# A change to a kernel

A Trainium2 kernel in Tile. Each change is traced through the code before it is run; then its result is given, and at the end why.

## The kernel

This version passes the check below. Parts that the changes do not touch are left out, as marked.

~~~python
from contextlib import ExitStack
import concourse.bass as bass
import concourse.tile as tile
from concourse import mybir
from concourse.bass import ts
from concourse.masks import make_identity
from concourse._compat import with_exitstack
F32 = mybir.dt.float32
AF = mybir.ActivationFunctionType
ALU = mybir.AluOpType
AX = mybir.AxisListType
PSUM = bass.MemoryType.PSUM
DRAM = bass.MemoryType.DRAM
P = 128
T = 512
NB = T // P
EPS = 1e-5
NORM_MIN = 1e-12
TOP_K = 6
BIG = 1610612736.0
I32 = mybir.dt.int32
PAD = -1.2345678e33
GONE = -3.0e38
def alive(gen):
    try:
        next(gen)
    except StopIteration:
        return False
    return True
def rounds(k):
    for _ in range(k):
        yield
def beside(gens, gap):
    gens, going, wait = list(gens), [], 0
    while gens or going:
        going = [g for g in going if alive(g)]
        if gens and wait <= 0:
            g = gens.pop(0)
            wait = gap
            if alive(g):
                going.append(g)
        wait -= 1
        if gens or going:
            yield
# ... lines 45 to 65 left out
):
    nc = tc.nc
    L, D = x.shape
    KD = D // P
    DI = w_dt_t.shape[0]
    M = DI // P
    G = M // 2
    NS = a_log.shape[1]
    TAPS = w_conv.shape[1]
    H = TAPS - 1
    SIZES = [T // 2] + [T] * (L // T - 1) + [T // 2]
    NC = len(SIZES)
    AT = [sum(SIZES[:c]) for c in range(NC)]
    E = router_t.shape[1]
    IS = sh_gate_t.shape[1]
    NSH = IS // P
    ID = D
    WT = D + 1
    RW = WT + E
    LANES = 3
    AHEAD = 2
    BANKS = 3
    SLOTS = (L - SIZES[-1]) * TOP_K // P + E - 1
    SLOTS += SLOTS % 2
    DUMMY = float(SLOTS * P)
    QC = -(-SLOTS // P)
    full = [max(0, (AT[c + 1] * TOP_K // P - (E - 1)) // 2 * 2) for c in range(NC - 1)]
    full[NC - 2] = SLOTS
    def blocks(c):
        return SIZES[c] // P
    const = ctx.enter_context(tc.tile_pool(name="const", bufs=1))
    stat = ctx.enter_context(tc.tile_pool(name="stat", bufs=1))
    q1 = ctx.enter_context(tc.tile_pool(name="q1", bufs=1))
    q2 = ctx.enter_context(tc.tile_pool(name="q2", bufs=2))
    dram = ctx.enter_context(tc.tile_pool(name="dram", bufs=2, space=DRAM))
    dr1 = ctx.enter_context(tc.tile_pool(name="dr1", bufs=1, space=DRAM))
    ps_m = ctx.enter_context(tc.tile_pool(name="ps_m", bufs=BANKS, space=PSUM))
    ctx.enter_context(tc.manual_schedule())
    held = [0]
    def room():
        while held[0] >= BANKS:
            yield
    def bank(name):
        held[0] += 1
        return ps_m.tile([P, T], F32, tag="mm", name=name)
    def free():
        held[0] -= 1
    threads = []
    def step():
        threads[:] = [g for g in threads if alive(g)]
    def drain(*gens):
        while any(g in threads for g in gens):
            step()
    ident = const.tile([P, P], F32, tag="ident", name="ident")
    make_identity(nc, ident)
    def normalize(rows, name):
        n = len(rows)
        mv = stat.tile([P, 16, 2], F32, tag="mv", name=f"mv_{name}", bufs=2)[:, :n]
        for b, row in enumerate(rows):
            st = stat.tile([P, 6], F32, tag="bn", name=f"bn_{name}_{b}", bufs=2)
            nc.vector.bn_stats(st, row)
            nc.vector.bn_aggr(mv[:, b, :], st)
        rstd = stat.tile([P, 16], F32, tag="rstd", name=f"rstd_{name}", bufs=2)[:, :n]
        nc.vector.tensor_scalar_add(rstd, mv[:, :, 1], EPS)
        yield
        nc.scalar.activation(rstd, rstd, AF.Sqrt)
        yield
        nc.vector.reciprocal(rstd, rstd)
        shift = stat.tile([P, 16], F32, tag="shift", name=f"shift_{name}", bufs=2)[:, :n]
        nc.vector.scalar_tensor_tensor(
            shift, mv[:, :, 0], -1.0, rstd, ALU.mult, ALU.mult
        )
        yield
        for b, row in enumerate(rows):
            nc.scalar.activation(
                row, row, AF.Identity, bias=shift[:, b : b + 1], scale=rstd[:, b : b + 1]
            )
    def load_expert_constants():
        nc.sync.dma_start(rw, router_t.rearrange("(k p) e -> p k e", p=P))
        nc.sync.dma_start(sbias, score_bias.partition_broadcast(P))
        nc.sync.dma_start(sg_w, sh_gate_t.rearrange("(k p) i -> p k i", p=P))
        nc.sync.dma_start(su_w, sh_up_t.rearrange("(k p) i -> p k i", p=P))
        nc.sync.dma_start(sd_w, sh_down_t.rearrange("(k p) d -> p k d", p=P))
        nc.vector.tensor_scalar_mul(sd_w, sd_w, 0.5)
    rw = const.tile([P, KD, E], F32, tag="rw", name="rw")
    sbias = const.tile([P, E], F32, tag="sbias", name="sbias")
    sg_w = const.tile([P, KD, IS], F32, tag="sg_w", name="sg_w")
    su_w = const.tile([P, KD, IS], F32, tag="su_w", name="su_w")
    sd_w = const.tile([P, NSH, D], F32, tag="sd_w", name="sd_w")
    ones = const.tile([P, P], F32, tag="ones", name="ones")
    nc.vector.memset(ones, 1.0)
    upto = const.tile([P, P], F32, tag="upto", name="upto")
# ... lines 158 to 161 left out
    rows_i = const.tile([P, L // P + 1], I32, tag="rows_i", name="rows_i")
    nc.gpsimd.iota(rows_i, pattern=[[P, L // P + 1]], base=0, channel_multiplier=1)
    place_i = const.tile([P, QC], I32, tag="place_i", name="place_i")
    nc.gpsimd.iota(place_i, pattern=[[P * P, QC]], base=0, channel_multiplier=P)
    place = const.tile([P, QC], F32, tag="place", name="place")
    nc.vector.tensor_copy(place, place_i)
    expert_i = const.tile([P, E], I32, tag="expert_i", name="expert_i")
    nc.gpsimd.iota(expert_i, pattern=[[1, E]], base=0, channel_multiplier=0)
    expert_no = const.tile([P, E], F32, tag="expert_no", name="expert_no")
    nc.vector.tensor_copy(expert_no, expert_i)
    rows_f = const.tile([P, L // P + 1], F32, tag="rows_f", name="rows_f")
    nc.vector.tensor_copy(rows_f, rows_i)
    blank = const.tile([P, RW], F32, tag="blank", name="blank")
    nc.vector.memset(blank, 0.0)
    nc.vector.tensor_copy(blank[:, ID : ID + 1], rows_f[:, L // P : L // P + 1])
    run = const.tile([P, E], F32, tag="run", name="run")
    given = const.tile([P, E], F32, tag="given", name="given")
    done = const.tile([P, E], F32, tag="done", name="done")
    opened = const.tile([P, E], F32, tag="opened", name="opened")
    total = const.tile([P, 2], F32, tag="total", name="total")
    lst = const.tile([P, 2, QC], F32, tag="lst", name="lst")
    for t in (run, given, done, opened, total, lst):
        nc.vector.memset(t, 0.0)
    xs = dr1.tile([(SLOTS + 1) * P, RW], F32, tag="xs", name="xs")
    acc = [dr1.tile([L + P, D], F32, tag=f"acc{i}", name=f"acc_{i}") for i in range(LANES)]
    def bound(c):
        return AT[c + 1] * TOP_K // P + E - 1 if c < NC - 2 else SLOTS + 1
    cleared_for = []
    def blanked(lo, hi, c):
        for j in range(lo, hi, 4):
            k = min(j + 4, hi)
            i = nc.sync.dma_start(
                xs[j * P : k * P, :].rearrange("(j p) f -> p j f", p=P),
                blank.unsqueeze(1).to_broadcast([P, k - j, RW]),
            )
            for v in puts + reads:
                tc.declare_no_dep(i.ins, v, reason="tiles not begun")
            cleared_for.append((c, i.ins))
            yield
    def cleared():
        for i in range(LANES):
            for lo in range(0 if i else L, L + P, T):
                hi = min(lo + T, L + P)
                nc.sync.dma_start(
                    acc[i][lo:hi, :].rearrange("(j p) f -> p j f", p=P),
                    blank[:, :D].unsqueeze(1).to_broadcast([P, (hi - lo) // P, D]),
                )
                yield
    row_of, x1T_of, hms_of, puts_of = {}, {}, {}, {}
    z_done, copied, turned_out = set(), set(), set()
    puts, reads, adds = [], [], []
    def prepare(c):
        nb, Tc = blocks(c), SIZES[c]
        row = row_of[c]
        x1T = q1.tile([P, KD, T], F32, tag="x1T", name=f"x1T_{c}")
        prob = stat.tile([P, NB, E], F32, tag="prob", name=f"prob_{c}")[:, :nb]
        mask = stat.tile([P, NB, E], F32, tag="mask", name=f"mask_{c}")[:, :nb]
        hms = []
        x1T_of[c], hms_of[c] = x1T, hms
        def turned(k):
            yield from room()
            pt = bank(f"pt_{c}_{k}")
            for b in range(nb):
                nc.tensor.transpose(pt[:, ts(b, P)], row[:, b, ts(k, P)], ident)
            yield
            nc.scalar.copy(x1T[:, k, :Tc], pt[:, :Tc])
            free()
        yield from beside([turned(k) for k in range(KD)], 1)
# ... lines 230 to 244 left out
        mx = stat.tile([P, NB], F32, tag="mx", name=f"mx_{c}")[:, :nb]
# ... lines 246 to 251 left out
        sm = stat.tile([P, NB], F32, tag="sm", name=f"sm_{c}")[:, :nb]
# ... lines 253 to 255 left out
        score = stat.tile([P, NB, E + 2], F32, tag="score", name=f"score_{c}")[:, :nb]
        left = stat.tile([P, NB, E + 2], F32, tag="left", name=f"left_{c}")[:, :nb]
        top = stat.tile([P, NB, 8], F32, tag="top", name=f"top_{c}")[:, :nb]
# ... lines 259 to 270 left out
        sm = stat.tile([P, NB], F32, tag="psm", name=f"psm_{c}")[:, :nb]
# ... lines 272 to 274 left out
        nc.vector.tensor_mul(
            row[:, :nb, WT:RW], prob, sm.unsqueeze(2).to_broadcast([P, nb, E])
        )
        if c < NC - 1:
            yield from ranked(c, mask)
        def shared(i):
            yield from room()
            pg = bank(f"spg_{c}_{i}")
            for k in range(KD):
                nc.tensor.matmul(
                    pg[:, :Tc], sg_w[:, k, ts(i, P)], x1T[:, k, :Tc],
                    start=(k == 0), stop=(k == KD - 1),
                )
            yield
            gt = q1.tile([P, T], F32, tag="sg", name=f"sg_{c}_{i}")[:, :Tc]
            nc.scalar.activation(gt, pg[:, :Tc], AF.Tanh, scale=0.5)
            yield
            hm = q2.tile([P, T], F32, tag="shm", name=f"shm_{c}_{i}")[:, :Tc]
            nc.vector.scalar_tensor_tensor(hm, gt, 1.0, pg[:, :Tc], ALU.add, ALU.mult)
            free()
            yield from room()
            pu = bank(f"spu_{c}_{i}")
            for k in range(KD):
                nc.tensor.matmul(
                    pu[:, :Tc], su_w[:, k, ts(i, P)], x1T[:, k, :Tc],
                    start=(k == 0), stop=(k == KD - 1),
                )
            yield
            yield
            nc.vector.tensor_mul(hm, hm, pu[:, :Tc])
            free()
            hms.append(hm)
        for i in range(NSH):
            yield from shared(i)
        if c == NC - 1:
            return
        for h in range(nb // 2):
            yield
            yield from room()
            po = bank(f"spo_{c}_{h}").rearrange("p (b d) -> p b d", d=D)
            for b in range(2):
# ... lines 316 to 322 left out
            base = q1.tile([P, 2, D], F32, tag="base", name=f"base_{c}_{h}")
# ... lines 324 to 332 left out
    def ranked(c, mask):
        nb = blocks(c)
        at = stat.tile([P, NB, 8], I32, tag="at", name=f"at_{c}")[:, :nb]
        def sm_tile(what, shape=None):
            return stat.tile(shape or [P, E], F32, tag=what, name=f"{what}_{c}")
        before = sm_tile("before", [P, NB, E])[:, :nb]
# ... lines 339 to 356 left out
        up, down = sm_tile("up"), sm_tile("down")
        half = (P - 1) / 2.0
        nc.vector.tensor_scalar(up, pc, half, BIG, ALU.add, ALU.add)
        nc.vector.tensor_scalar_add(up, up, -BIG)
        if c < NC - 2:
            nc.vector.tensor_scalar(down, pc, -half, BIG, ALU.add, ALU.add)
            nc.vector.tensor_scalar_add(down, down, -BIG)
        else:
            nc.vector.tensor_copy(down, up)
        new, end, start = sm_tile("new"), sm_tile("end"), sm_tile("start")
# ... lines 367 to 378 left out
        def wide(t):
            return t.unsqueeze(1).to_broadcast([P, nb, E])
# ... lines 381 to 392 left out
        part, fin = sm_tile("part"), sm_tile("fin")
# ... lines 394 to 400 left out
        base, first = sm_tile("base_e"), sm_tile("first")
# ... lines 402 to 419 left out
        def wide_q(t):
            return t.unsqueeze(1).to_broadcast([P, QC, E])
# ... lines 422 to 428 left out
        li = stat.tile([P, 2, QC], I32, tag="li", name=f"li_{c}")
# ... lines 430 to 442 left out
        order = dram.tile([2, QC * P], I32, tag="order", name=f"order_{c}")
# ... lines 444 to 446 left out
    def copies(c, at):
        row, n = row_of[c], 0
        for b in range(blocks(c)):
            for k in range(TOP_K):
# ... lines 451 to 454 left out
                i = nc.gpsimd.indirect_dma_start(
                    out=xs,
                    out_offset=bass.IndirectOffsetOnAxis(ap=at[:, b, k : k + 1], axis=0),
                    in_=row[:, b, :],
                    in_offset=None,
                )
# ... lines 461 to 471 left out
    def behind_puts(ins, c):
# ... lines 473 to 479 left out
        for name in puts_of[c]:
            tc.add_manual_dep(
# ... lines 482 to 485 left out
    def loaded(c, j, weights):
# ... lines 487 to 500 left out
        xt = q2.tile([P, 2, D + 1], F32, tag="xt", name=f"xt_{j}", bufs=3)
        wt = q2.tile([P, 2], F32, tag="wt", name=f"wt_{j}", bufs=8)
        gu, dn = [], []
        for i in range(2):
# ... lines 505 to 515 left out
            t = weights.tile([P, KD, 2 * P], F32, tag="gu", name=f"gu_{j + i}", bufs=6)
# ... lines 517 to 520 left out
            t = weights.tile([P, D], F32, tag="dn", name=f"dn_{j + i}", bufs=8)
            nc.sync.dma_start(t, down_t[bass.ds(e, 1), :, :].rearrange("o p d -> p (o d)"))
            dn.append(t)
        return xt, wt, gu, dn
    def turned_rows(j, xt):
        yield from room()
        pt = bank(f"pt_{j}")
        pt4 = pt.rearrange("p (i k t) -> p i k t", i=2, k=KD)
        for i in range(2):
            for k in range(KD):
                nc.tensor.transpose(pt4[:, i, k, :], xt[:, i, ts(k, P)], ident)
        yield
        xT = q2.tile([P, 2, KD, P], F32, tag="xsT", name=f"xsT_{j}")
        nc.scalar.copy(xT.rearrange("p i k t -> p (i k t)"), pt)
        free()
        no = q2.tile([P, 2], I32, tag="no", name=f"no_{j}", bufs=8)
        nc.scalar.copy(no, xt[:, :, D])
        turned_out.add(j)
        yield
        return xT, no
    def added(j, po, wt, no):
        yt = q2.tile([P, 2, D], F32, tag="yt", name=f"yt_{j}")
        for i in range(2):
            nc.scalar.mul(yt[:, i, :], po[:, i, :], wt[:, i : i + 1])
        free()
        yield
        for i in range(2):
            yield
            a = nc.gpsimd.indirect_dma_start(
                out=acc[(j + i) % LANES],
                out_offset=bass.IndirectOffsetOnAxis(ap=no[:, i : i + 1], axis=0),
                in_=yt[:, i, :],
                in_offset=None,
                compute_op=ALU.add,
            )
            adds.append(a.ins)
    def pair(j, xt, wt, gu, dn):
        xT, no = yield from turned_rows(j, xt)
        yield from room()
        pg = bank(f"pg_{j}").rearrange("p (h i t) -> p h i t", h=2, i=2)
        for h in range(2):
            for i in range(2):
                for k in range(KD):
                    nc.tensor.matmul(
                        pg[:, h, i, :], gu[i][:, k, ts(h, P)], xT[:, i, k, :],
                        start=(k == 0), stop=(k == KD - 1),
                    )
        yield
        gt = q2.tile([P, 2, P], F32, tag="gt", name=f"gt_{j}")
        nc.scalar.activation(gt, pg[:, 0, :, :], AF.Tanh, scale=0.5)
        yield
        hm = q2.tile([P, 2, P], F32, tag="hm", name=f"hm_{j}")
        nc.vector.scalar_tensor_tensor(gt, gt, 1.0, pg[:, 0, :, :], ALU.add, ALU.mult)
        nc.vector.tensor_mul(hm, gt, pg[:, 1, :, :])
        free()
        yield
        yield from room()
        po = bank(f"po_{j}").rearrange("p (i d) -> p i d", i=2)
        for i in range(2):
            nc.tensor.matmul(po[:, i, :], hm[:, i, :], dn[i], start=True, stop=True)
        yield
        yield from added(j, po, wt, no)
    def tiles(c, gap, js, weights, one):
        while c not in copied:
            yield
        if c == NC - 2:
            yield from rounds(4)
        st, going = {}, []
        for i in range(len(js) + AHEAD if js else 0):
            while i > 2 and i < len(js) and js[i - 3] not in turned_out:
                yield
            if i < len(js):
                st[i] = loaded(c, js[i], weights)
            k = i - AHEAD
            if 0 <= k < len(js):
                g = one(js[k], *st.pop(k))
                going.append(g)
                threads.append(g)
            yield from rounds(gap)
        while any(g in threads for g in going):
            yield
    def stage(c):
        return list(range(full[c - 1] if c else 0, full[c], 2))
    EARLY = 8
    with ExitStack() as c1:
        wp = c1.enter_context(tc.tile_pool(name="w1", bufs=1))
        p1 = c1.enter_context(tc.tile_pool(name="p1", bufs=1))
        p2 = c1.enter_context(tc.tile_pool(name="p2", bufs=2))
        p3 = c1.enter_context(tc.tile_pool(name="p3", bufs=3))
        qw = c1.enter_context(tc.tile_pool(name="qw", bufs=6))
        ps_y = c1.enter_context(tc.tile_pool(name="ps_y", bufs=1, space=PSUM))
        ps_a = c1.enter_context(tc.tile_pool(name="ps_a", bufs=3, space=PSUM))
        x_in = {}
        def load_x(c):
            t = p1.tile([P, NB, D], F32, tag="x", name=f"x_{c}")[:, : blocks(c)]
            nc.sync.dma_start(
                t, x[AT[c] : AT[c] + SIZES[c], :].rearrange("(b p) d -> p b d", p=P)
            )
            x_in[c] = t
        wcv = wp.tile([P, M, TAPS], F32, tag="wcv", name="wcv")
        nc.scalar.dma_start(wcv, w_conv.rearrange("(m p) k -> p m k", p=P))
        load_x(0)
        w_in = wp.tile([P, KD, 2 * DI], F32, tag="w_in", name="w_in")
        w_in_v = w_in_t.rearrange("(k p) o -> p k o", p=P)
        nc.sync.dma_start(w_in[:, :, :DI], w_in_v[:, :, :DI])
        bcv = wp.tile([P, M], F32, tag="bcv", name="bcv")
        bdt = wp.tile([P, M], F32, tag="bdt", name="bdt")
# ... lines 628 to 630 left out
        aneg = wp.tile([P, M, NS], F32, tag="aneg", name="aneg")
        nc.scalar.dma_start(aneg, a_log.rearrange("(m p) n -> p m n", p=P))
        w_bc = wp.tile([P, M, 2 * NS], F32, tag="w_bc", name="w_bc")
        nc.sync.dma_start(w_bc, w_bc_t.rearrange("(k p) o -> p k o", p=P))
        w_dt = wp.tile([P, M, DI], F32, tag="w_dt", name="w_dt")
        nc.sync.dma_start(w_dt, w_dt_t.rearrange("(k p) o -> p k o", p=P))
        nc.sync.dma_start(w_in[:, :, DI:], w_in_v[:, :, DI:])
        w_out = wp.tile([P, M, D], F32, tag="w_out", name="w_out")
        nc.sync.dma_start(w_out, w_out_t.rearrange("(k p) o -> p k o", p=P))
        taps = wp.tile([P, M, TAPS, P], F32, tag="taps", name="taps")
# ... lines 641 to 643 left out
        xin = wp.tile([P, M, H + T], F32, tag="xin", name="xin")
        nc.vector.memset(xin[:, :, :H], 0.0)
        hlast = wp.tile([P, NS, M], F32, tag="hlast", name="hlast")
# ... lines 647 to 650 left out
        def front(c, gap):
            nb, Tc = blocks(c), SIZES[c]
            xT = p2.tile([P, KD, T], F32, tag="xT", name=f"xT_{c}")
            xT_of[c] = xT
            def turned(k):
                yield from room()
                pt = bank(f"pxt_{c}_{k}")
                for b in range(nb):
                    nc.tensor.transpose(pt[:, ts(b, P)], x_in[c][:, b, ts(k, P)], ident)
                yield
                nc.scalar.copy(xT[:, k, :Tc], pt[:, :Tc])
                free()
# ... lines 663 to 669 left out
            u = p2.tile([P, M, T], F32, tag="u", name=f"u_{c}")[:, :, :Tc]
# ... lines 671 to 710 left out
            bc = p2.tile([2 * NS, T], F32, tag="bc", name=f"bc_{c}", bufs=1)[:, :Tc]
            nc.scalar.copy(bc, pb[: 2 * NS, :])
            free()
            dt = p2.tile([P, M, T], F32, tag="dt", name=f"dt_{c}")[:, :, :Tc]
            e = p1.tile([P, M, T], F32, tag="e", name=f"e_{c}")[:, :, :Tc]
            dt_of[c] = dt
            def stepped(m):
# ... lines 718 to 730 left out
                w = q1.tile([P, T], F32, tag="sg", name=f"w_{c}_{m}")[:, :Tc]
# ... lines 732 to 738 left out
            bcd = dram.tile([2 * NS, T], F32, tag="bcd", name=f"bcd_{c}")[:, :Tc]
# ... lines 740 to 749 left out
        def gate(c):
            while c - 1 not in z_done and c:
                yield
            z = p1.tile([P, NB, DI], F32, tag="z", name=f"z_{c}")[:, : blocks(c)]
            z_of[c] = z
            def projected(b):
                yield from room()
                pz = bank(f"pz_{c}_{b}")
                for k in range(KD):
                    nc.tensor.matmul(
                        pz, xT_of[c][:, k, ts(b, P)], w_in[:, k, DI:],
                        start=(k == 0), stop=(k == KD - 1),
                    )
                yield
                nc.scalar.copy(z[:, b, :], pz)
                free()
            yield from beside([projected(b) for b in range(blocks(c))], 2)
        def last_gate():
            yield from gate(NC - 1)
            yield
            nc.scalar.activation(z_of[NC - 1], z_of[NC - 1], AF.Silu)
            gated.add(NC - 1)
        def tail(c):
            nb = blocks(c)
            row = q1.tile([P, NB, RW], F32, tag="row", name=f"row_{c}")
            row_of[c] = row
            nc.sync.dma_start(
                row[:, :nb, :D],
                x[AT[c] : AT[c] + SIZES[c], :].rearrange("(b p) d -> p b d", p=P),
            )
            while (c, G - 1) not in multiplied:
                yield
            z = z_of[c]
            def turned(b, gts):
                yield from room()
                pg = bank(f"pgt_{c}_{b}")
                for k in range(M):
                    nc.tensor.transpose(pg[:, ts(k, P)], z[:, b, ts(k, P)], ident)
                yield
                gt = q2.tile([P, T], F32, tag="shm", name=f"gyt_{c}_{b}")
                nc.scalar.copy(gt, pg)
                free()
                gts[b] = gt
            for h in range(nb // 2):
                gts = {}
                yield from beside([turned(b, gts) for b in (2 * h, 2 * h + 1)], 1)
                yield
                yield from room()
                po = bank(f"px1_{c}_{h}").rearrange("p (b d) -> p b d", d=D)
                for b in range(2):
                    for k in range(M):
                        nc.tensor.matmul(
                            po[:, b, :], gts[2 * h + b][:, ts(k, P)], w_out[:, k, :],
                            start=(k == 0), stop=(k == M - 1),
                        )
                if h == nb // 2 - 1:
                    z_done.add(c)
                yield
                yield
                part = row[:, 2 * h : 2 * h + 2, :D]
                nc.vector.tensor_add(part, po, part)
                free()
            yield from normalize([row[:, b, :D] for b in range(nb)], f"a{c}")
            yield
            yield from prepare(c)
# ... lines 815 to 818 left out
        PER = G * NS * 2
        def load_bc(s, which):
            if s >= len(units) // 2:
                return
            c, g, n, _ = units[2 * s]
            t = p3.tile(
                [P, T], F32, tag="bc"[which] + "b", name=f"{'bc'[which]}b_{c}_{g}_{n}"
            )[:, : SIZES[c]]
            nc.sync.dma_start(
                t, bcd_of[c][2 * n + which : 2 * n + which + 1, :].partition_broadcast(P)
            )
            (c_of if which else b_of)[s] = t
        def du_at(q):
            if q >= len(units):
                return
            c, g, n, i = units[q]
            du = p3.tile([P, T], F32, tag="du", name=f"du_{q}", bufs=6)[:, : SIZES[c]]
            nc.gpsimd.tensor_mul(du, u_of[c][:, 2 * g + i, :], b_of[q // 2])
            du_of[q] = du
        def exp_at(q):
            if q >= len(units):
                return
            c, g, n, i = units[q]
            m = 2 * g + i
            h = ps_a.tile([P, T], F32, tag="h", name=f"h_{q}")[:, : SIZES[c]]
            nc.scalar.activation(
                h, dt_of[c][:, m, :], AF.Exp, scale=aneg[:, m, n : n + 1]
            )
            h_of[q] = h
        def keep(q):
            c, g, n, i = units[q]
            if c + 1 < NC:
                m = 2 * g + i
                nc.scalar.copy(hlast[:, n, m : m + 1], h_of[q][:, SIZES[c] - 1 : SIZES[c]])
        pending, multiplied = [], set()
        def summed(q):
            c, g, n, i = units[q]
            nb = blocks(c)
            if n == 0 and i == 0:
                y_of[c, g] = [
                    ps_y.tile([P, 2, DI // G], F32, tag=f"y{h}", name=f"y_{c}_{g}_{h}")
                    for h in range(nb // 2)
                ]
            hc = hc_of.pop(q)
            for b in range(nb):
                nc.tensor.matmul(
                    y_of[c, g][b // 2][:, b % 2, ts(i, P)], hc[:, ts(b, P)], ident,
                    start=(n == 0 and i == 0 and b % 2 == 0),
                    stop=(n == NS - 1 and i == 1 and b % 2 == 1),
                    is_transpose=True,
                )
        def multiply(c, g):
            assert c in gated
            for h, y in enumerate(y_of.pop((c, g))):
                part = z_of[c][:, 2 * h : 2 * h + 2, ts(g, DI // G)]
                nc.vector.tensor_mul(part, y, part)
            multiplied.add((c, g))
        pt = bank("warm")
        for _ in range(8):
# ... lines 878 to 880 left out
        first = front(0, 1)
        blanks = blanked(0, bound(0), 0)
        threads.append(first)
        while first in threads:
# ... lines 885 to 900 left out
        for q, (c, g, n, i) in enumerate(units):
            if q % PER == 0:
# ... lines 903 to 909 left out
                if c + 1 < NC:
                    mains.append(front(c + 1, 3))
                else:
                    mains.append(last_gate())
                if 0 < c < NC - 1:
                    ahead = blanked(bound(c - 1), bound(c), c)
                if 2 <= c:
                    late = tiles(c - 2, 4, stage(c - 2), qw, pair)
                    threads.append(late)
                if c == NC - 1:
                    early = tiles(NC - 2, 3, stage(NC - 2)[:EARLY], qw, pair)
                    threads.append(early)
                threads.extend(mains)
            if q % 4 == 0 and 0 < c < NC - 1:
                alive(ahead)
# ... lines 925 to 937 left out
            hc = p3.tile([P, T], F32, tag="hc", name=f"hc_{q}", bufs=6)[:, : SIZES[c]]
# ... lines 939 to 949 left out
            step()
            if q % PER == PER - 6:
                drain(*mains)
            if q % PER == PER - 1 and 0 < c < NC - 1:
                assert not alive(ahead)
        while pending:
            summed(pending.pop(0))
        step()
        multiply(NC - 1, G - 1)
        last_tail = tail(NC - 1)
        threads.append(last_tail)
        drain(last_tail, late, early)
    fw = ctx.enter_context(tc.tile_pool(name="fw", bufs=1))
    f2 = ctx.enter_context(tc.tile_pool(name="f2", bufs=2))
    f3 = ctx.enter_context(tc.tile_pool(name="f3", bufs=3))
    ps_o = ctx.enter_context(tc.tile_pool(name="ps_o", bufs=1, space=PSUM))
    ps_g = ctx.enter_context(tc.tile_pool(name="ps_g", bufs=3, space=PSUM))
    EG = 4
    last = NC - 1
    nb, Tc = blocks(last), SIZES[last]
    row, x1T, hms = row_of[last], x1T_of[last], hms_of[last]
    sums = [ps_o.tile([P, T], F32, tag=f"o{b}", name=f"o_{b}")[:, :D] for b in range(nb)]
    GU = KD * 2 * P
    wall = fw.tile([P, E, GU + D], F32, tag="wall", name="wall")
    def pair_of(j, xt, wt, es, _):
        xT, no = yield from turned_rows(j, xt)
        yield from room()
        pg = bank(f"pg_{j}").rearrange("p (i h t) -> p i h t", h=2, i=2)
        for i in range(2):
            for k in range(KD):
                w = wall[:, bass.ds(es[i], 1), ts(k, 2 * P)].rearrange("p o i -> p (o i)")
                nc.tensor.matmul(
                    pg[:, i].rearrange("p h t -> p (h t)"), xT[:, i, k, :], w,
                    start=(k == 0), stop=(k == KD - 1),
                )
        yield
        gt = f3.tile([P, 2, P], F32, tag="gtr", name=f"gt_{j}")
        nc.scalar.activation(gt, pg[:, :, 0, :], AF.Tanh, scale=0.5)
        yield
        nc.vector.scalar_tensor_tensor(gt, gt, 1.0, pg[:, :, 0, :], ALU.add, ALU.mult)
        nc.vector.tensor_mul(gt, gt, pg[:, :, 1, :])
        free()
        yield
        yield from room()
        pt = bank(f"pht_{j}")
        for i in range(2):
            nc.tensor.transpose(pt[:, ts(i, P)], gt[:, i, :], ident)
        yield
        hT = f3.tile([P, 2, P], F32, tag="hT", name=f"hT_{j}")
        nc.scalar.copy(hT.rearrange("p i t -> p (i t)"), pt[:, : 2 * P])
        free()
        yield
        yield from room()
        po = bank(f"po_{j}").rearrange("p (i d) -> p i d", i=2)
        for i in range(2):
            w = wall[:, bass.ds(es[i], 1), GU:].rearrange("p o i -> p (o i)")
            nc.tensor.matmul(po[:, i, :], hT[:, i, :], w, start=True, stop=True)
        yield
        yield from added(j, po, wt, no)
    columns, through = {}, []
    def weights():
        yield from room()
        pw = bank("pw")
        for b in range(nb):
            nc.tensor.transpose(pw[:E, ts(b, P)], row[:, b, WT:RW], ident)
        yield
        ct = f2.tile([E, T], F32, tag="ct", name="ct", bufs=1)[:, :Tc]
        nc.scalar.copy(ct, pw[:E, :Tc])
        free()
        yield
        cd = dram.tile([E, T], F32, tag="cd", name="cd", bufs=1)[:, :Tc]
        nc.sync.dma_start(cd, ct)
        yield
        for e in range(0, E, EG):
            while e >= 3 * EG and e - 2 * EG - 1 not in done_with:
                yield
            cb = f2.tile([P, EG, T // 2], F32, tag="cb", name=f"cb_{e}", bufs=3)
            nc.sync.dma_start(cb, cd[e : e + EG, :].partition_broadcast(P))
            for i in range(EG):
                columns[e + i] = cb[:, i, :]
            yield
    def second(hm, w, first, final):
        for b in range(nb):
            nc.tensor.matmul(sums[b], hm[:, ts(b, P)], w, start=first, stop=final)
    def expert(e):
        while e not in columns:
            yield
        yield from room()
        pg = ps_g.tile([P, T], F32, tag="g", name=f"pg_all_{e}")[:, :Tc]
        pu = bank(f"pu_all_{e}")[:, :Tc]
        for h, p in enumerate((pg, pu)):
            for k in range(KD):
                nc.tensor.matmul(
                    p, wall[:, e, (2 * k + h) * P : (2 * k + h + 1) * P], x1T[:, k, :Tc],
                    start=(k == 0), stop=(k == KD - 1),
                )
        yield
        g = f3.tile([P, Tc], F32, tag="g", name=f"g_all_{e}")
        nc.scalar.activation(g, pg, AF.Tanh, scale=0.5)
        yield
        nc.vector.scalar_tensor_tensor(g, g, 1.0, pg, ALU.add, ALU.mult)
        nc.vector.tensor_mul(g, g, columns[e])
        hm = f3.tile([P, Tc], F32, tag="hm", name=f"hm_all_{e}")
        nc.vector.tensor_mul(hm, g, pu)
        free()
        done_with.add(e)
        yield
        through.append(e)
        second(hm, wall[:, e, GU:], False, len(through) == E)
    def walls():
        for e in range(E):
            nc.sync.dma_start(
                wall[:, e, :GU].rearrange("p (k i) -> p k i", k=KD),
                gate_up_t[e].rearrange("(k p) i -> p k i", p=P),
            )
            nc.sync.dma_start(wall[:, e, GU:], down_t[e])
            if e % 2:
                yield
        stored.append(True)
    def dense():
        for i in range(NSH):
            second(hms[i], sd_w[:, i, :], i == 0, False)
        for e in range(E):
            g = expert(e)
            threads.append(g)
            yield from rounds(2)
            while HALF <= e + 1 and rest in threads:
                yield
        while g in threads:
            yield
        yield
        o = f2.tile([P, nb, D], F32, tag="last", name="out_last", bufs=1)
        for b in range(nb):
            nc.vector.tensor_add(o[:, b, :], sums[b], row[:, b, :D])
        yield from normalize([o[:, b, :] for b in range(nb)], f"f{last}")
        yield
        nc.sync.dma_start(
            out[AT[last] :, :].rearrange("(b p) d -> p b d", p=P), o
        )
    def finish(cs):
        while rest in threads:
            yield
        loads = []
        for c in cs:
            t = [
                f2.tile([P, NB, D], F32, tag=f"out{i}", name=f"out_{c}_{i}")
                for i in range(LANES)
            ]
            for i in range(LANES):
                nc.sync.dma_start(
                    t[i][:, : blocks(c)],
                    acc[i][AT[c] : AT[c] + SIZES[c], :].rearrange("(b p) d -> p b d", p=P),
                )
            loads.append(t)
            yield
        rows = []
        for c, t in zip(cs, loads):
            yield
            a = t[0][:, : blocks(c)]
            for b in t[1:]:
                nc.vector.tensor_add(a, a, b[:, : blocks(c)])
            rows += [a[:, b, :] for b in range(blocks(c))]
        yield from normalize(rows, f"f{cs[0]}")
        yield
        for c, t in zip(cs, loads):
            nc.sync.dma_start(
                out[AT[c] : AT[c] + SIZES[c], :].rearrange("(b p) d -> p b d", p=P),
                t[0][:, : blocks(c)],
            )
    def finishes():
        for lo in range(0, last, 2):
            yield from finish(list(range(lo, min(lo + 2, last))))
    def last_tiles():
        while not stored:
            yield
        yield from tiles(NC - 2, 3, stage(NC - 2)[EARLY:], None, pair_of)
    stored, done_with = [], set()
    HALF = 14
    rest = last_tiles()
    threads += [walls(), weights(), dense(), rest, finishes()]
    while threads:
        step()
def kernel(**inputs):
    import numpy as np
    import concourse.bacc as _bacc
    import concourse.tile as _tile
    from concourse import mybir as _mybir
    from concourse.bass_utils import run_bass_kernel_spmd as _run
    a = {k: np.asarray(v) for k, v in inputs.items()}
    x = a["L0_attn_x"]
    w_bc = np.stack([a["L0_attn_W_B"], a["L0_attn_W_C"]], axis=1)
    w_bc = w_bc.reshape(-1, w_bc.shape[-1])
    ins = {
        "x": x.reshape(-1, x.shape[-1]),
        "w_in_t": a["L0_attn_W_in"].T,
        "w_conv": a["L0_attn_W_conv"][:, 0, :],
        "b_conv": a["L0_attn_b_conv"],
        "w_dt_t": a["L0_attn_W_dt"].T,
        "b_dt": a["L0_attn_b_dt"],
        "w_bc_t": w_bc.T,
        "a_log": a["L0_attn_A_log"],
        "w_out_t": a["L0_attn_W_out"].T,
        "router_t": a["L0_ffn_router_weight"].T,
        "score_bias": a["L0_ffn_e_score_bias"],
        "gate_up_t": a["L0_ffn_gate_up_proj"].transpose(0, 2, 1),
        "down_t": a["L0_ffn_down_proj"].transpose(0, 2, 1),
        "sh_gate_t": a["L0_ffn_shared_gate_w"].T,
        "sh_up_t": a["L0_ffn_shared_up_w"].T,
        "sh_down_t": a["L0_ffn_shared_down_w"].T,
    }
    nc = _bacc.Bacc("TRN2", target_bir_lowering=False, num_devices=1)
    arrays, args = {}, []
    for name, v in ins.items():
        v = np.ascontiguousarray(v)
        arrays[f"in_{name}_dram"] = v
        args.append(
            nc.dram_tensor(
                f"in_{name}_dram", v.shape, _mybir.dt.from_np(v.dtype), kind="ExternalInput"
            ).ap()
        )
    shape = ins["x"].shape
    args.append(
        nc.dram_tensor(
            "out_0_dram", shape, _mybir.dt.from_np(np.dtype("float32")), kind="ExternalOutput"
        ).ap()
    )
    with _tile.TileContext(nc) as tc:
        kernel_body(tc, *args)
    r = _run(nc, [arrays], core_ids=[0])
    return r.results[0]["out_0_dram"].reshape(x.shape)
~~~

## The check

Each version is built for the chip and then run in the instruction-level simulator with its race detector on. The run must end, and the outputs must be finite and agree with the reference within bounds. A version can fail by a data race, a semaphore race, a deadlock, NaN or inf, wrong values, a read of memory that it has not written, or a refusal by the build. The simulator fills memory that was never written with NaN and refuses most reads of bytes that still belong to an earlier tile. Tile gives a tile its slot at its first write; tiles of one tag take their slots in the order in which the code first writes them, while other ready work may be reordered; a deadlock over slots is found when the kernel is built.

## Change 1, to the kernel above

~~~diff
--- before.py
+++ after.py
@@ -75,22 +75,23 @@
     H = TAPS - 1
     SIZES = [T // 2] + [T] * (L // T - 1) + [T // 2]
     NC = len(SIZES)
-    AT = [sum(SIZES[:c]) for c in range(NC)]
+    AT = [sum(SIZES[:c]) for c in range(NC + 1)]
     E = router_t.shape[1]
     IS = sh_gate_t.shape[1]
     NSH = IS // P
     ID = D
     WT = D + 1
     RW = WT + E
-    LANES = 3
+    LANES = 4
     AHEAD = 2
     BANKS = 3
-    SLOTS = (L - SIZES[-1]) * TOP_K // P + E - 1
+    MORE = 5
+    SLOTS = L * TOP_K // P + E - 1
     SLOTS += SLOTS % 2
     DUMMY = float(SLOTS * P)
     QC = -(-SLOTS // P)
-    full = [max(0, (AT[c + 1] * TOP_K // P - (E - 1)) // 2 * 2) for c in range(NC - 1)]
-    full[NC - 2] = SLOTS
+    full = [max(0, (AT[c + 1] * TOP_K // P - (E - 1)) // 2 * 2) for c in range(NC)]
+    full[NC - 1] = SLOTS
     def blocks(c):
         return SIZES[c] // P
     const = ctx.enter_context(tc.tile_pool(name="const", bufs=1))
@@ -101,15 +102,24 @@
     dr1 = ctx.enter_context(tc.tile_pool(name="dr1", bufs=1, space=DRAM))
     ps_m = ctx.enter_context(tc.tile_pool(name="ps_m", bufs=BANKS, space=PSUM))
     ctx.enter_context(tc.manual_schedule())
-    held = [0]
+    held, turn = [0], [0]
+    pools = [ps_m] * BANKS
     def room():
-        while held[0] >= BANKS:
+        while held[0] >= len(pools):
             yield
     def bank(name):
         held[0] += 1
-        return ps_m.tile([P, T], F32, tag="mm", name=name)
+        turn[0] += 1
+        return pools[turn[0] % len(pools)].tile([P, T], F32, tag="mm", name=name)
     def free():
         held[0] -= 1
+    live = {}
+    def take(tag, n):
+        while live.get(tag, 0) >= n:
+            yield
+        live[tag] = live.get(tag, 0) + 1
+    def give(tag):
+        live[tag] -= 1
     threads = []
     def step():
         threads[:] = [g for g in threads if alive(g)]
@@ -185,7 +195,7 @@
     xs = dr1.tile([(SLOTS + 1) * P, RW], F32, tag="xs", name="xs")
     acc = [dr1.tile([L + P, D], F32, tag=f"acc{i}", name=f"acc_{i}") for i in range(LANES)]
     def bound(c):
-        return AT[c + 1] * TOP_K // P + E - 1 if c < NC - 2 else SLOTS + 1
+        return AT[c + 1] * TOP_K // P + E - 1 if c < NC - 1 else SLOTS + 1
     cleared_for = []
     def blanked(lo, hi, c):
         for j in range(lo, hi, 4):
@@ -275,8 +285,7 @@
         nc.vector.tensor_mul(
             row[:, :nb, WT:RW], prob, sm.unsqueeze(2).to_broadcast([P, nb, E])
         )
-        if c < NC - 1:
-            yield from ranked(c, mask)
+        yield from ranked(c, mask)
         def shared(i):
             yield from room()
             pg = bank(f"spg_{c}_{i}")
@@ -306,8 +315,6 @@
             hms.append(hm)
         for i in range(NSH):
             yield from shared(i)
-        if c == NC - 1:
-            return
         for h in range(nb // 2):
             yield
             yield from room()
@@ -358,7 +365,7 @@
         half = (P - 1) / 2.0
         nc.vector.tensor_scalar(up, pc, half, BIG, ALU.add, ALU.add)
         nc.vector.tensor_scalar_add(up, up, -BIG)
-        if c < NC - 2:
+        if c < NC - 1:
             nc.vector.tensor_scalar(down, pc, -half, BIG, ALU.add, ALU.add)
             nc.vector.tensor_scalar_add(down, down, -BIG)
         else:
@@ -523,6 +530,7 @@
             dn.append(t)
         return xt, wt, gu, dn
     def turned_rows(j, xt):
+        yield from take("xsT", 2)
         yield from room()
         pt = bank(f"pt_{j}")
         pt4 = pt.rearrange("p (i k t) -> p i k t", i=2, k=KD)
@@ -538,7 +546,8 @@
         turned_out.add(j)
         yield
         return xT, no
-    def added(j, po, wt, no):
+    def added(j, po, wt, no, lane):
+        yield from take("yt", 2)
         yt = q2.tile([P, 2, D], F32, tag="yt", name=f"yt_{j}")
         for i in range(2):
             nc.scalar.mul(yt[:, i, :], po[:, i, :], wt[:, i : i + 1])
@@ -547,13 +556,14 @@
         for i in range(2):
             yield
             a = nc.gpsimd.indirect_dma_start(
-                out=acc[(j + i) % LANES],
+                out=acc[lane + (j + i) % 2],
                 out_offset=bass.IndirectOffsetOnAxis(ap=no[:, i : i + 1], axis=0),
                 in_=yt[:, i, :],
                 in_offset=None,
                 compute_op=ALU.add,
             )
             adds.append(a.ins)
+        give("yt")
     def pair(j, xt, wt, gu, dn):
         xT, no = yield from turned_rows(j, xt)
         yield from room()
@@ -565,6 +575,8 @@
                         pg[:, h, i, :], gu[i][:, k, ts(h, P)], xT[:, i, k, :],
                         start=(k == 0), stop=(k == KD - 1),
                     )
+        give("xsT")
+        yield from take("hm", 2)
         yield
         gt = q2.tile([P, 2, P], F32, tag="gt", name=f"gt_{j}")
         nc.scalar.activation(gt, pg[:, 0, :, :], AF.Tanh, scale=0.5)
@@ -578,15 +590,19 @@
         po = bank(f"po_{j}").rearrange("p (i d) -> p i d", i=2)
         for i in range(2):
             nc.tensor.matmul(po[:, i, :], hm[:, i, :], dn[i], start=True, stop=True)
-        yield
-        yield from added(j, po, wt, no)
+        give("hm")
+        give("dn")
+        yield
+        yield from added(j, po, wt, no, 0)
     def tiles(c, gap, js, weights, one):
         while c not in copied:
             yield
-        if c == NC - 2:
+        if c >= NC - 2:
             yield from rounds(4)
         st, going = {}, []
         for i in range(len(js) + AHEAD if js else 0):
+            if i < len(js) and weights is not None:
+                yield from take("dn", 4)
             while i > 2 and i < len(js) and js[i - 3] not in turned_out:
                 yield
             if i < len(js):
@@ -601,13 +617,12 @@
             yield
     def stage(c):
         return list(range(full[c - 1] if c else 0, full[c], 2))
-    EARLY = 8
+    qw = ctx.enter_context(tc.tile_pool(name="qw", bufs=6))
     with ExitStack() as c1:
         wp = c1.enter_context(tc.tile_pool(name="w1", bufs=1))
         p1 = c1.enter_context(tc.tile_pool(name="p1", bufs=1))
         p2 = c1.enter_context(tc.tile_pool(name="p2", bufs=2))
         p3 = c1.enter_context(tc.tile_pool(name="p3", bufs=3))
-        qw = c1.enter_context(tc.tile_pool(name="qw", bufs=6))
         ps_y = c1.enter_context(tc.tile_pool(name="ps_y", bufs=1, space=PSUM))
         ps_a = c1.enter_context(tc.tile_pool(name="ps_a", bufs=3, space=PSUM))
         x_in = {}
@@ -917,7 +932,7 @@
                     late = tiles(c - 2, 4, stage(c - 2), qw, pair)
                     threads.append(late)
                 if c == NC - 1:
-                    early = tiles(NC - 2, 3, stage(NC - 2)[:EARLY], qw, pair)
+                    early = tiles(NC - 2, 3, stage(NC - 2), qw, pair)
                     threads.append(early)
                 threads.extend(mains)
             if q % 4 == 0 and 0 < c < NC - 1:
@@ -958,19 +973,14 @@
         multiply(NC - 1, G - 1)
         last_tail = tail(NC - 1)
         threads.append(last_tail)
-        drain(last_tail, late, early)
+        while NC - 1 not in z_done or late in threads:
+            step()
     fw = ctx.enter_context(tc.tile_pool(name="fw", bufs=1))
-    f2 = ctx.enter_context(tc.tile_pool(name="f2", bufs=2))
     f3 = ctx.enter_context(tc.tile_pool(name="f3", bufs=3))
-    ps_o = ctx.enter_context(tc.tile_pool(name="ps_o", bufs=1, space=PSUM))
-    ps_g = ctx.enter_context(tc.tile_pool(name="ps_g", bufs=3, space=PSUM))
-    EG = 4
-    last = NC - 1
-    nb, Tc = blocks(last), SIZES[last]
-    row, x1T, hms = row_of[last], x1T_of[last], hms_of[last]
-    sums = [ps_o.tile([P, T], F32, tag=f"o{b}", name=f"o_{b}")[:, :D] for b in range(nb)]
+    pools += [ctx.enter_context(tc.tile_pool(name="ps_n", bufs=MORE, space=PSUM))] * MORE
     GU = KD * 2 * P
     wall = fw.tile([P, E, GU + D], F32, tag="wall", name="wall")
+    sums = fw.tile([P, L // P, D], F32, tag="sums", name="sums")
     def pair_of(j, xt, wt, es, _):
         xT, no = yield from turned_rows(j, xt)
         yield from room()
@@ -982,6 +992,7 @@
                     pg[:, i].rearrange("p h t -> p (h t)"), xT[:, i, k, :], w,
                     start=(k == 0), stop=(k == KD - 1),
                 )
+        give("xsT")
         yield
         gt = f3.tile([P, 2, P], F32, tag="gtr", name=f"gt_{j}")
         nc.scalar.activation(gt, pg[:, :, 0, :], AF.Tanh, scale=0.5)
@@ -1005,57 +1016,7 @@
             w = wall[:, bass.ds(es[i], 1), GU:].rearrange("p o i -> p (o i)")
             nc.tensor.matmul(po[:, i, :], hT[:, i, :], w, start=True, stop=True)
         yield
-        yield from added(j, po, wt, no)
-    columns, through = {}, []
-    def weights():
-        yield from room()
-        pw = bank("pw")
-        for b in range(nb):
-            nc.tensor.transpose(pw[:E, ts(b, P)], row[:, b, WT:RW], ident)
-        yield
-        ct = f2.tile([E, T], F32, tag="ct", name="ct", bufs=1)[:, :Tc]
-        nc.scalar.copy(ct, pw[:E, :Tc])
-        free()
-        yield
-        cd = dram.tile([E, T], F32, tag="cd", name="cd", bufs=1)[:, :Tc]
-        nc.sync.dma_start(cd, ct)
-        yield
-        for e in range(0, E, EG):
-            while e >= 3 * EG and e - 2 * EG - 1 not in done_with:
-                yield
-            cb = f2.tile([P, EG, T // 2], F32, tag="cb", name=f"cb_{e}", bufs=3)
-            nc.sync.dma_start(cb, cd[e : e + EG, :].partition_broadcast(P))
-            for i in range(EG):
-                columns[e + i] = cb[:, i, :]
-            yield
-    def second(hm, w, first, final):
-        for b in range(nb):
-            nc.tensor.matmul(sums[b], hm[:, ts(b, P)], w, start=first, stop=final)
-    def expert(e):
-        while e not in columns:
-            yield
-        yield from room()
-        pg = ps_g.tile([P, T], F32, tag="g", name=f"pg_all_{e}")[:, :Tc]
-        pu = bank(f"pu_all_{e}")[:, :Tc]
-        for h, p in enumerate((pg, pu)):
-            for k in range(KD):
-                nc.tensor.matmul(
-                    p, wall[:, e, (2 * k + h) * P : (2 * k + h + 1) * P], x1T[:, k, :Tc],
-                    start=(k == 0), stop=(k == KD - 1),
-                )
-        yield
-        g = f3.tile([P, Tc], F32, tag="g", name=f"g_all_{e}")
-        nc.scalar.activation(g, pg, AF.Tanh, scale=0.5)
-        yield
-        nc.vector.scalar_tensor_tensor(g, g, 1.0, pg, ALU.add, ALU.mult)
-        nc.vector.tensor_mul(g, g, columns[e])
-        hm = f3.tile([P, Tc], F32, tag="hm", name=f"hm_all_{e}")
-        nc.vector.tensor_mul(hm, g, pu)
-        free()
-        done_with.add(e)
-        yield
-        through.append(e)
-        second(hm, wall[:, e, GU:], False, len(through) == E)
+        yield from added(j, po, wt, no, 2)
     def walls():
         for e in range(E):
             nc.sync.dma_start(
@@ -1066,67 +1027,41 @@
             if e % 2:
                 yield
         stored.append(True)
-    def dense():
-        for i in range(NSH):
-            second(hms[i], sd_w[:, i, :], i == 0, False)
-        for e in range(E):
-            g = expert(e)
-            threads.append(g)
-            yield from rounds(2)
-            while HALF <= e + 1 and rest in threads:
-                yield
-        while g in threads:
-            yield
-        yield
-        o = f2.tile([P, nb, D], F32, tag="last", name="out_last", bufs=1)
-        for b in range(nb):
-            nc.vector.tensor_add(o[:, b, :], sums[b], row[:, b, :D])
-        yield from normalize([o[:, b, :] for b in range(nb)], f"f{last}")
-        yield
-        nc.sync.dma_start(
-            out[AT[last] :, :].rearrange("(b p) d -> p b d", p=P), o
-        )
-    def finish(cs):
-        while rest in threads:
-            yield
-        loads = []
-        for c in cs:
-            t = [
-                f2.tile([P, NB, D], F32, tag=f"out{i}", name=f"out_{c}_{i}")
-                for i in range(LANES)
-            ]
-            for i in range(LANES):
-                nc.sync.dma_start(
-                    t[i][:, : blocks(c)],
-                    acc[i][AT[c] : AT[c] + SIZES[c], :].rearrange("(b p) d -> p b d", p=P),
-                )
-            loads.append(t)
-            yield
-        rows = []
-        for c, t in zip(cs, loads):
-            yield
-            a = t[0][:, : blocks(c)]
-            for b in t[1:]:
-                nc.vector.tensor_add(a, a, b[:, : blocks(c)])
-            rows += [a[:, b, :] for b in range(blocks(c))]
-        yield from normalize(rows, f"f{cs[0]}")
-        yield
-        for c, t in zip(cs, loads):
-            nc.sync.dma_start(
-                out[AT[c] : AT[c] + SIZES[c], :].rearrange("(b p) d -> p b d", p=P),
-                t[0][:, : blocks(c)],
-            )
+    FEW, MANY = 2, 4
+    def rows_of(t, b, n):
+        return t[b * P : (b + n) * P, :].rearrange("(b p) d -> p b d", p=P)
+    def halfway():
+        while early in threads or last_tail in threads:
+            yield
+        for b in range(0, L // P, FEW):
+            other = qw.tile([P, FEW, D], F32, tag="gu", name=f"other_{b}")
+            nc.sync.dma_start(sums[:, b : b + FEW, :], rows_of(acc[0], b, FEW))
+            nc.sync.dma_start(other, rows_of(acc[1], b, FEW))
+            yield from rounds(6)
+            nc.vector.tensor_add(sums[:, b : b + FEW, :], sums[:, b : b + FEW, :], other)
+    def finish(b):
+        part = wall[:, b : b + MANY, :].rearrange("p e i -> p (e i)")
+        part = part[:, : 2 * MANY * D].rearrange("p (l b d) -> p l b d", l=2, d=D)
+        for i in range(2):
+            nc.sync.dma_start(part[:, i], rows_of(acc[2 + i], b, MANY))
+        yield
+        whole = sums[:, b : b + MANY, :]
+        for i in range(2):
+            nc.vector.tensor_add(whole, whole, part[:, i])
+        yield from normalize([sums[:, b + i, :] for i in range(MANY)], f"f{b}")
+        yield
+        nc.sync.dma_start(rows_of(out, b, MANY), whole)
     def finishes():
-        for lo in range(0, last, 2):
-            yield from finish(list(range(lo, min(lo + 2, last))))
+        while rest in threads or half in threads:
+            yield
+        yield from beside([finish(b) for b in range(0, L // P, MANY)], 1)
     def last_tiles():
         while not stored:
             yield
-        yield from tiles(NC - 2, 3, stage(NC - 2)[EARLY:], None, pair_of)
-    stored, done_with = [], set()
-    HALF = 14
-    rest = last_tiles()
-    threads += [walls(), weights(), dense(), rest, finishes()]
+        yield from tiles(NC - 1, 3, stage(NC - 1), None, pair_of)
+    stored = []
+    rest, half = last_tiles(), halfway()
+    threads += [walls(), rest, half, finishes()]
     while threads:
         step()
 def kernel(**inputs):
~~~

### Trace

1. The diff, hunk by hunk.
- Sizes: `AT` gains an entry; `LANES` goes 3 to 4; `SLOTS` now counts all of `L`; `full` has NC entries, the last being `SLOTS`.
- `bank`/`room`: a list `pools` replaces the single pool; `take`/`give` counters are added.
- `bound`: the `SLOTS + 1` case moves from `c >= NC - 2` to `c >= NC - 1`.
- `prepare`: the last chunk now also runs `ranked` and stores `base`. `ranked` rounds `down` differently until the last chunk.
- `turned_rows`, `added`, `pair`, `tiles`: counters on tags xsT, yt, hm, dn; `added` takes a lane.
- `qw` moves to the outer stack. `early` takes all of stage NC-2. The drain at the end of c1 becomes a wait on `z_done` and `late`.
- After c1: ps_o, ps_g and f2 go, and ps_n (5 banks) and `sums` come. The dense path goes; `halfway` and a new `finish` come.

2. Shapes. `bank(...).rearrange("p (b d) -> p b d", d=D)` with two blocks in 512 columns, also filled as `i=2, k=KD` blocks of 128, gives D = 256 and KD = 2. L and E are not printed. For worked numbers take L = 2048 and E = 16: SIZES = 256, 512, 512, 512, 256, NC = 5, AT = 0, 256, 768, 1280, 1792, 2048. Now SLOTS = 96 + 15 = 111, rounded to 112, and `xs` has 113 blocks. QC = 1. The findings below must hold for other values too.

3. PSUM. Inside c1: ps_m 3, ps_y with y0 and y1 2, ps_a 3, eight in all. After c1: ps_m 3 and ps_n 5, eight of 8 banks. The ceiling holds.

4. Does anything still emitted after c1 closes use a c1 tile? The wait is `while NC - 1 not in z_done or late in threads`. In `tail`, `z_done.add(c)` stands after the last matmuls that read `w_out`; what follows there uses `po`, `row`, `normalize` and `prepare`, whose visible tiles come from const, stat, q1, q2, dram, dr1, ps_m and ps_n. `early` uses `qw`, now in the outer stack. The visible lines close this; parts of `prepare` are left out.

5. Can the counters stall Python for ever? A pair takes dn on load and gives it after the `po` matmuls, so at most four pairs stand between. Two may hold hm; at most two others can sit on a `pg` bank at `take("hm", 2)`. With three banks, one bank is left for a `po`, apart from short users that free by themselves. The `po` holder at `take("yt", 2)` waits on threads that only need more steps, since `give("yt")` follows two plain yields. No stall appears.

6. `bank` picks `pools[turn[0] % len(pools)]`. With eight entries, turns 0, 1, 2 modulo 8 fall in ps_m and the rest in ps_n. Could a fourth live tile fall in ps_m while `held` is below 8? It needs a bank held while eight later ones are allocated. Such a write would wait for a release, and a cycle needs that release to depend on work behind the write. Holds are a few yields long, but a wait on hm or yt stretches one. This is possible but not established.

7. Lanes. `acc[lane + (j + i) % 2]` uses lanes 0, 1 for `pair` and 2, 3 for `pair_of`; stages start even, so j + i alternates. `cleared` zeroes lanes 1 to 3 over all rows and lane 0 from L up; lane 0 below L gets `base`, now for every chunk. It now has 16 yields instead of 11 at the numbers above. The lines driving `cleared` are left out, so whether it finishes cannot be seen.

8. Blanking of `xs`. Rows that no token fills must be zeroed, with the discard row number in column ID, by `blanked`. The visible calls are `blanks = blanked(0, bound(0), 0)` and, inside the unit loop, `if 0 < c < NC - 1: ahead = blanked(bound(c - 1), bound(c), c)`. Neither is changed. Trips at the example numbers: c = 0 covers 0 to 27; c = 1 covers 27 to 51; c = 2 covers 51 to 75; c = 3 covers 75 to bound(3).

9. In the old code bound(NC-2) was `SLOTS + 1`, so the c = 3 trip reached the end, dummy block included. Now bound(3) = 1792 * 6 / 128 + 15 = 99. The last piece, 99 to bound(4) = 113, would need a call with c = 4. The guard `c < NC - 1` excludes it, both where `ahead` is made and where it is stepped (`if q % 4 == 0 and 0 < c < NC - 1`). Could an omitted line make the call? No hunk touches one, and the old coverage already ended at `SLOTS + 1` with c = NC-2. So blocks 99 to 112 of `xs` are never blanked. In general the gap is bound(NC-2) to SLOTS, never empty: at least the last chunk's 256 * 6 / 128 = 12 blocks, plus the dummy.

10. Are those blocks read? `stage(NC - 1)` is `range(full[3], 112, 2)`, with full[3] = (84 - 15) // 2 * 2 = 68, and `pair_of` runs on every one. Only the indirect puts of `copies` can fill blocks of `xs` past 98, and they write one row per token and choice. An expert's last opened block is partial unless its rows just fill it; blocks that never open exist too, since SLOTS is the upper bound (111 plus rounding). `DUMMY = float(SLOTS * P)` names block 112 as the stand-in row start for unused places. With 112 places for at most 111 blocks, at least one list entry has no block of its own. The code of `loaded` and of the list is partly left out, but whether an unused entry points at its own place or at DUMMY, both lie in the unblanked range.

11. What follows: the loads of `xt` read rows of `xs` that were never written, NaN in the simulator. `turned_rows` transposes `xt`, and `nc.scalar.copy(no, xt[:, :, D])` takes the row index of the scatter-add from its column `D`. The gate weight in `wt` is presumably loaded from the same rows, in lines left out. Before, blanked rows gave zero and a discard row past L.

12. Remaining places. `wall` reused in `finish`: four entries hold 4 * 768 = 3072 elements, and 2 * 4 * 256 = 2048 are used; it is emitted only once `rest` has left `threads`, so no later emission reads weights there. `finish` over b = 0, 4, 8, 12 stays inside E = 16. `halfway` uses tag gu at [P, 2, 256], the same size as the weights. `beside` staggers four normalizes over two slots per stat tag; the third waits for the first one's ScalarE pass, whose VectorE inputs were issued earlier, so no cycle shows.

13. Weighing. The unblanked tail of `xs` is met on every schedule, because the last stage statically covers it. Possible slot trouble (step 6) is weaker. The simulator's NaN fill should surface as NaN in the rows of `xs` that are loaded. A report naming an unwritten read or an out-of-range index is the near alternative. The forecast is a NaN failure.

Verdict before the run: it produces NaN or inf (chance of passing: 4 in 100).

### Result

The version produced NaN or inf.

~~~text
NonfiniteError: xs_117 has 32896 nan elements, 100%
~~~

## Trying a fix

Step 9 found it: no call blanks `bound(NC - 2)` to `SLOTS + 1`. The message's 32896 is 128 × 257, one `xs` block of `D + 1` columns, and 100% NaN fits a block without puts. All three guards on `ahead` must admit the last chunk.

~~~diff
--- before.py
+++ after.py
@@ -927,5 +927,5 @@
                 else:
                     mains.append(last_gate())
-                if 0 < c < NC - 1:
+                if 0 < c:
                     ahead = blanked(bound(c - 1), bound(c), c)
                 if 2 <= c:
@@ -936,5 +936,5 @@
                     threads.append(early)
                 threads.extend(mains)
-            if q % 4 == 0 and 0 < c < NC - 1:
+            if q % 4 == 0 and 0 < c:
                 alive(ahead)
             if i == 0:
@@ -966,5 +966,5 @@
             if q % PER == PER - 6:
                 drain(*mains)
-            if q % PER == PER - 1 and 0 < c < NC - 1:
+            if q % PER == PER - 1 and 0 < c:
                 assert not alive(ahead)
         while pending:
~~~

The last trip now blanks through `SLOTS`, before `last_tail` issues the last chunk's puts. It has four pieces at the trace's example numbers, fewer than a middle trip's six, so the assertion should hold. Earlier puts and stages stay below `bound(NC - 2)`. Left-out ordering around `cleared_for`, the longer `cleared` run and faults behind the NaN remain risks; a pass is more likely than not. Chance of passing: 66 in 100.

The patched version passed the check.

The pass confirms the missing last trip and that the NaN hid no second fault in the simulator; the patched version was not run on a chip. The patch cures the fault and gives up no part of the change. Restoring `c < NC - 2` in `bound` is another place, untested. The try's "one `xs` block of `D + 1` columns" is wrong as worded: `xs` has `RW` columns, and 257 fits the `D + 1` columns of them that `xt` has room for.

## Why change 1 failed

The check fills unwritten memory with NaN, and the code needs every row that a stage can read written first, by a blank or a put. Before change 1 the guards were the same, but `c < NC - 2` in `bound` made the call for `NC - 2` reach `SLOTS + 1`. On a chip the result would likely be wrong too: leftover DRAM bytes in column `D` become `no`, the row index of an accumulating scatter.

The trace in hindsight. The forecast was right, by the right cause. Steps 8 to 10 decided it: the unchanged guard against the moved case in `bound`, then the static range of `stage(NC - 1)`. One premise is false: step 6 says that a fourth live tile in `ps_m` needs a bank held while eight later ones are allocated. When `pools` grows from three entries to eight, `last_tail` and `early` may still hold three `ps_m` banks, and the very next turn can fall in `ps_m` if it is 0, 1 or 2 modulo 8. The forecast did not rest on it. Step 5 miscounts the plain yields between `take("yt", 2)` and `give("yt")`: there are three, which changes nothing. It also overlooks that a pair takes `dn` when it is loaded and starts only `AHEAD` loads later. `late` and `early` could each hold two loaded pairs that have not started and both wait in `take("dn", 4)`; no printed line excludes that stall, and the patched version did not meet it. L and E were example values. Step 11's `wt` was a presumption, and steps 4, 7 and 10 leaned on left-out lines. The bank rotation doubted in step 6 is unchanged in the patched version, as are the counters of step 5 and the reuse in step 12, so those doubts close in the simulator.

To carry over. When a change moves the last case of a bound function, recheck every unchanged guard that calls it, and compare the union of ranges written, by clears or by other stores, with the range later read.
